# A change to a kernel

A Trainium2 kernel in raw Bass. Each change is traced through the code before it is run; then its result is given, and at the end why.

## The inputs

From the reference program:

~~~python
kernel_name = 'mk_sandwich_d2_jaxref_r8_0720e9'
~~~

The reference program's inputs, by name, type and shape:

~~~text
L0_attn_h: float32 [2, 512, 256]
L0_attn_wq: float32 [2048, 256]
L0_attn_bq: float32 [2048]
L0_attn_wk: float32 [2048, 256]
L0_attn_bk: float32 [2048]
L0_attn_wv: float32 [2048, 256]
L0_attn_bv: float32 [2048]
L0_attn_wo: float32 [256, 2048]
L0_attn_bo: float32 [256]
L0_attn_ln_g: float32 [256]
L0_attn_ln_b: float32 [256]
L0_ffn_gate_W_packed: int32 [2048, 128]
L0_ffn_gate_scales: float32 [2048, 8]
L0_ffn_up_W_packed: int32 [2048, 128]
L0_ffn_up_scales: float32 [2048, 8]
L0_ffn_down_W_packed: int32 [256, 1024]
L0_ffn_down_scales: float32 [256, 64]
L1_attn_W_qkv: float32 [768, 256]
L1_attn_W_out: float32 [256, 256]
L1_ffn_lut: float32 [16]
L1_ffn_gate_idx: int32 [688, 256]
L1_ffn_up_idx: int32 [688, 256]
L1_ffn_down_idx: int32 [256, 688]
~~~

## The kernel

This version passes the check below. Parts that the changes do not touch are left out, as marked.

~~~python
from contextlib import ExitStack
import concourse.bass as bass
from concourse import mybir
ALU = mybir.AluOpType
ACT = mybir.ActivationFunctionType
AX_X = mybir.AxisListType.X
F32 = mybir.dt.float32
F16 = mybir.dt.float16
BF16 = mybir.dt.bfloat16
FP8 = mybir.dt.float8e4
I32 = mybir.dt.int32
U16 = mybir.dt.uint16
U8 = mybir.dt.uint8
P = 128
B, S, D = 2, 512, 256
TPB = S // P
KC = D // P
# ... lines 18 to 21 left out
X_SCALE = 16.0
W_SCALE = 256.0
# ... lines 24 to 30 left out
LOWS_AT = {**{s: (s + 3,) for s in range(-1, GROUP - 3)}, **{s: (GROUP + i,) for i, s in enumerate(LATE_LOWS)}}
# ... lines 32 to 51 left out
FT = D // P
ATT_SCALE = 16.0
CUM_EPS = 1e-9
OUT1_SCALE = (D // 16) ** -0.5
FFN_SCALE = 1 / W_SCALE
ATT1_SCALE = OUT1_SCALE / (ATT_SCALE * W_SCALE)
# ... lines 58 to 66 stand in the diff
LOOKUPS = 2 * PAIRS
HIT_AT = {12: 0, 13: 1, 14: 2, 15: 3, 16: 4, 18: 5, 20: 6, 25: 7, 28: 8}
LOOKED_UP_AT = {14: 0, 15: 1, 16: 2, 17: 3, 18: 4, 19: 5, 24: 6, 31: 7, 32: 8}
CODES_AT = {9: 0, 11: 1, 13: 2, 14: 3, 15: 4, 16: 5, 19: 6, 21: 7, 26: 8}
GATE_PAIRS = -(-GU_COLS // 512)
UNIT = S // 2
A_UNITS = 2 * B
ROWS_OF = ((0, TPB), (TPB, 2 * TPB), (TPB, TPB + 2), (TPB + 2, 2 * TPB))
# ... lines 75 to 80 stand in the diff
SHIFTED = tuple(e for e in EVENTS if e[:2] in ((0, 0), (0, 1), (1, 0), (1, 2), (2, 0), (2, 2)))
COPIED = ((0, 0), (0, 1), (3, 0))
SUMS = ((0, 0), (0, 1), (1, 3), (3, 0), (2, 3), (3, 2), (3, 3))
ADDS = ((0, 1), (1, 0), (1, 2), (2, 0), (1, 3), (2, 2), (2, 3), (3, 0), (3, 2), (3, 3))
TURNS = ((0, 0), (0, 1), (1, 0), (1, 1))
HALF_TURNS = ((2, 0), (2, 1), (2, 2), (3, 0), (3, 1), (2, 3), (3, 2), (3, 3))
def sandwich(nc, x_in, per_head, bqT, bkT, bvT, bo, gT, bT, ropes, w1T, packed, scales, codes, lut, out):
    with ExitStack() as ctx:
        def sb(name, shape, dt):
            return ctx.enter_context(nc.sbuf_tensor(name, shape, dt))
        def sem(name):
            return ctx.enter_context(nc.semaphore(name))
        bank = [ctx.enter_context(nc.psum_tensor(f"bank{i}", [P, 512], F32)) for i in range(8)]
        acc_bank, row_bank, proj_bank, o_bank = bank[0:2], bank[2:6], bank[6], bank[7]
        S_bank, T_bank = row_bank[0:2], row_bank[2:4]
        x = sb("x", [P, B * TPB, D], F32)
        xa = sb("xa", [P, B * TPB, D], F32)
        nrm = sb("nrm", [P, B * TPB, D], F32)
# ... lines 99 to 111 left out
        xT = sb("xT", [P, 2, S], F32)
        stage = sb("stage", [P, 4, W_COLS], F32)
        xTh = sb("xTh", [P, KC, B * S], F16)
        xTl = sb("xTl", [P, KC, B * S], F16)
# ... lines 116 to 121 left out
        wh, wl = ([a[:, 4 * i:4 * i + 4, :].rearrange("p h n -> p (h n)") for i in range(4)] for a in (w_all_h, w_all_l))
# ... lines 123 to 125 left out
        bo_row = sb("bo_row", [P, D], F32)
        ln_g = sb("ln_g", [P, KC], F32)
        ln_b = sb("ln_b", [P, KC], F32)
        rope = sb("rope", [P, 2, S], F32)
        w1h = sb("w1h", [P, KC, DW], F16)
        w1l = sb("w1l", [P, KC, DW], F16)
# ... lines 132 to 135 left out
        w2dh = sb("w2dh", [P, DOWN_COLS], F16)
        w2dl = sb("w2dl", [P, DOWN_COLS], F16)
# ... lines 138 to 141 left out
        twice = sb("twice", [P, HALF], F32)
        spread = sb("spread", [P, LUT // 2, P], F16)
        turned = sb("turned", [P, 2, 4, S], F32)
        rr = sb("rr", [P, 2, S], F32)
        qkh = sb("qkh", [P, 2, 2, S], F16)
        qkl = sb("qkl", [P, 2, 2, S], F16)
        vh = sb("vh", [P, 2, S], F16)
        vl = sb("vl", [P, 2, S], F16)
# ... lines 150 to 154 left out
        pT = sb("pT", [P, 2, TPB, 2, S], F16)
        oh = sb("oh", [P, 2, S], F16)
        hot_more = sb("hot_more", [P, 2, 2, S], F16)
        ol = sb("ol", [P, 2, S], F16)
        gel = turned[:, 0, 0:2, :]
        inter = turned[:, 0, 2:4, :]
        spare = turned[:, 1, :, :]
        prob = pT[:, :, :, :, :].rearrange("p w k i n -> p (w k i n)").bitcast(F32).rearrange(
            "p (w k n) -> p w k n", w=2, n=S)
        row_parts = [parts[:, q * (q + 1) * P:(q + 1) * (q + 2) * P].rearrange("p (k i n) -> p k i n", i=2, n=P)
                     for q in range(TPB)]
        ih = [qkh[:, i, 0, :] for i in range(2)]
        il = [qkl[:, i, 0, :] for i in range(2)]
        G_bank, U_bank = S_bank, T_bank
# ... lines 169 to 172 left out
        def bits_of(pair):
            return bits[pair if pair < 2 else 2 + pair % 2]
# ... lines 175 to 183 left out
        firsts, lasts = slice(0, S, UNIT), slice(UNIT - 1, S, UNIT)
        atth = [parts[:, i * S:(i + 1) * S] for i in range(2)]
        attl = [parts[:, (2 + i) * S:(3 + i) * S] for i in range(2)]
        fh = [w.rearrange("p (c n) -> p c n", c=NIBBLES) for w in wh[0:3]]
        fl = [w.rearrange("p (c n) -> p c n", c=NIBBLES) for w in wl[0:3]]
# ... lines 189 to 199 left out
        s_idx = [sem(f"s_idx{i}") for i in range(4)]
        s_lut = sem("s_lut")
        d_bits = sem("d_bits")
        a_byte = sem("a_byte")
# ... lines 204 to 209 stand in the diff
        d_hot = sem("d_hot")
        t_lut = sem("t_lut")
        a_w2 = sem("a_w2")
        g_twice = sem("g_twice")
        d_entry = sem("d_entry")
        t_gate = sem("t_gate")
        t_up = sem("t_up")
        t_down = sem("t_down")
        a_gelu = sem("a_gelu")
        d_inter = sem("d_inter")
        a_ih = sem("a_ih")
        g_il = sem("g_il")
# ... lines 222 to 234 left out
        g_attl = sem("g_attl")
        t_out1 = sem("t_out1")
# ... lines 237 to 293 left out
        def of_head(h, w, c=0):
            o = w * D + c * DK
            n = D if w == 3 else DK
# ... lines 297 to 299 left out
        def q_piece(j):
            c0 = j // 3 * Q_COLS
            return j % 3, slice(c0, c0 + Q_COLS)
        def lookup(s):
            c0, n = CHUNKS[s // 2]
            rows = slice(s % 2 * HALF, (s % 2 + 1) * HALF)
            if c0 < GU_COLS:
                return c0, n, rows, wh[3][rows, c0:c0 + n], wl[3][rows, c0:c0 + n]
            return c0, n, rows, w2dh[rows, c0 - GU_COLS:c0 - GU_COLS + n], w2dl[rows, c0 - GU_COLS:c0 - GU_COLS + n]
# ... lines 309 to 312 left out
        def row_slice(part):
            return slice(*ROWS_OF[part])
# ... lines 315 to 329 left out
        def tokens(u):
            return slice(u * UNIT, (u + 1) * UNIT)
        def pieces_of(n):
            if RUN2 <= n < RUN3:
                unit, j = B + (n - RUN2) // RUN2_HALF, (n - RUN2) % RUN2_HALF
            elif n >= RUN4:
                unit, j = B + (n - RUN4) // RUN4_HALF, (n - RUN4) % RUN4_HALF
            else:
# ... lines 338 to 344 stand in the diff
            return o_bank if u < 2 and w else proj_bank
        def rotations(u, w):
            return 2 * u + w if u else 1
        def there(u):
# ... lines 349 to 360 left out
        def _(sp):
# ... lines 362 to 416 left out
            for s in range(LOOKUPS):
# ... lines 418 to 420 left out
                for h in range(2):
                    sp.dma_start(idx[h * HALF:(h + 1) * HALF, s % 4, 0:n], codes[rows, c0:c0 + n]).then_inc(s_idx[s % 4], 16)
# ... lines 423 to 428 left out
        def _(pool):
# ... lines 430 to 443 left out
            pool.tensor_tensor(twice[:, :], identf[:, 0:HALF], identf[:, HALF:P], ALU.add).then_inc(g_twice, 1)
            def low_w(j):
                pool.wait_ge(a_wh, j + 1)
                pool.tensor_tensor(w_low(j), stage[:, j % 4, :], w_high(j), ALU.subtract).then_inc(g_wl, 1)
# ... lines 448 to 454 left out
            def rotate(u):
                b, h, p = head(u)
                low, high = slice(0, HALF), slice(HALF, P)
# ... lines 458 to 467 left out
                for w, part in enumerate((low, high)[0:1 if u == 0 else 2]):
                    pool.tensor_tensor(rr[low, w, :], cos_a[part], sin_b[part], ALU.subtract)
                    pool.tensor_tensor(rr[high, w, :], cos_b[part], sin_a[part], ALU.add).then_inc(g_rot, 1)
            def low_qk(u):
# ... lines 472 to 475 left out
                for w in range(2):
                    pool.wait_ge(a_qkh, 2 * u + w + 1)
                    pool.tensor_tensor(qkl[:, p, w, :], rr[:, w, :], qkh[:, p, w, :], ALU.subtract).then_inc(g_qkl, 1)
# ... lines 479 to 487 left out
            def scaled(j):
                pool.wait_ge(d_bits, 2 * (j // 2) + 2)
                if j >= 3:
                    pool.wait_ge(d_fl, j - 2)
# ... lines 492 to 501 stand in the diff
                pool.wait_ge(d_phi, 2 * u + 2)
                if u:
                    pool.wait_ge(d_att, u)
                pool.tensor_tensor(den, rows, k_sum, ALU.mult).then_inc(g_den, 1)
                pool.wait_ge(d_cum, u + 1)
                pool.tensor_tensor(num, rows, kv_sum, ALU.mult).then_inc(g_num, 1)
# ... lines 508 to 515 left out
            def low_att(u):
# ... lines 517 to 519 left out
                pool.tensor_tensor(attl[u % 2], att, atth[u % 2], ALU.subtract).then_inc(g_attl, 1)
# ... lines 521 to 527 left out
            for m in range(M_TILES):
                low_inter(m)
# ... lines 530 to 535 left out
            for m in range(M_TILES):
                low_inter(RUN2 + m)
# ... lines 538 to 547 left out
                    rstd_of(1, 2, "y")
                    low_att(1)
                if m == 9:
                    rstd_of(1, 2, "x")
                if m == 10:
# ... lines 553 to 564 stand in the diff
                if m == 1:
                    rstd_of(2, 2, "y")
                if m == 2:
                    rstd_of(2, 2, "x")
                if m == 3:
# ... lines 570 to 572 left out
            for m in range(I_TILES):
                low_inter(RUN4 + m)
# ... lines 575 to 583 left out
        def _(act):
# ... lines 585 to 591 left out
            def normal_x0(b, what):
                i = 1 if what == "nrm" else 2 + b
                dst, done = (nrm, a_nrm0) if what == "nrm" else (xa, a_xa)
# ... lines 595 to 598 left out
                last.then_inc(done, 1)
            def normal(part, dst, src):
                return [act.activation(dst[i], src[i], ACT.Identity, scale=rstd[:, t:t + 1], bias=shift[:, t:t + 1])
                        for i, t in enumerate(rows_of(part))]
            def sums_of(phase, part):
                if (phase, part) in COPIED:
                    return [nrm[:, t, :] for t in rows_of(part)]
                if phase == 2:
                    return [side_bank[t // 2 % 2][:, t % 2 * D:t % 2 * D + D] for t in rows_of(part)]
                return [acc_bank[t // 2 % 2][:, t % 2 * D:t % 2 * D + D] for t in rows_of(part)]
            def normal_y(phase, part):
                act.wait_ge(d_shift, SHIFTED.index((phase, part, "y")) + 1)
                for i, last in enumerate(normal(part, [nrm[:, t, :] for t in rows_of(part)], sums_of(phase, part))):
# ... lines 612 to 616 left out
            def high_xT0(b, cs=range(KC)):
                for c in cs:
                    act.wait_ge(d_xT, place(b) * KC + c + 1)
                    act.activation(xTh[:, c, b * S:(b + 1) * S], xT[:, c, :], ACT.Copy).then_inc(a_xTh, 1)
            def high_w(j):
                act.wait_ge(s_w[j % 4], 16 * (j // 4 + 1))
                last = act.activation(w_high(j), stage[:, j % 4, :], ACT.Copy, scale=W_SCALE)
                if j >= HEADS:
                    last = act.activation(stage[:, j % 4, :], stage[:, j % 4, :], ACT.Copy, scale=W_SCALE)
# ... lines 626 to 659 left out
            def high_v(u):
                b, h, p = head(u)
                act.wait_ge(t_v, u + 1)
                act.activation(vh[:, p, :], o_bank[:, :], ACT.Copy, scale=1 / (X_SCALE * W_SCALE)).then_inc(a_vh, 1)
# ... lines 664 to 702 left out
            def spread_entry(e):
                act.wait_ge(d_lut, 3)
                act.wait_ge(g_twice, 1)
                act.activation(spread[:, e, 0:HALF], twice[:, :], ACT.Copy, scale=lut_own[:, e:e + 1])
                act.activation(spread[:, e, HALF:P], twice[:, :], ACT.Copy, scale=lut_rest[:, e:e + 1]).then_inc(a_lut, 1)
            def high_fp4(j):
                w, cols = q_piece(j)
                act.wait_ge(g_w32, NIBBLES * (j + 1))
                act.activation(fh[w][:, :, cols], w32[j % 3][:, :, :], ACT.Copy, scale=W_SCALE * FP4_AS_FP8).then_inc(a_fh, 1)
            def high_xT(phase, b, cs=range(KC)):
                for c in cs:
                    act.wait_ge(t_xT, TURNS.index((phase, b)) * KC + c + 1)
                    act.activation(xTh[:, c, b * S:(b + 1) * S], turn_bank(phase, b, c)[:, :], ACT.Copy, scale=X_SCALE).then_inc(a_xTh, 1)
            def high_half(phase, u):
                act.wait_ge(t_xT, half_turn(phase, u) + 1)
                act.activation(xTh[:, :, tokens(u)], half_bank(phase, u)[:, :].rearrange("p (c n) -> p c n", n=UNIT),
                               ACT.Copy, scale=X_SCALE).then_inc(a_xTh, 1)
            def to_idx16(pair):
                n = CHUNKS[pair][1]
                s = 2 * (pair % 2)
                for i in range(2):
                    act.wait_ge(s_idx[s + i], 32 * (pair // 2 + 1))
                if pair == 1:
                    act.wait_ge(d_bits, Q_PIECES)
                if pair >= 2:
                    act.wait_ge(d_hot, 2 * (pair - 1))
                act.activation(idx16[pair % 2][:, :, 0:n], idx[:, s:s + 2, 0:n], ACT.Copy).then_inc(a_idx16, 1)
            def looked_up(s):
                c0, n, rows, w_h, w_l = lookup(s)
                act.wait_ge(t_lut, s // 2 + 1)
                act.activation(w_h, side_bank[1 - s % 2][0:HALF, 0:n], ACT.Copy)
                act.activation(w_l, side_bank[1 - s % 2][HALF:P, 0:n], ACT.Copy).then_inc(a_w2, 1)
            def gate_of(n, func, rows=P):
                act.wait_ge(t_gate, n + 1)
                if n >= 2:
                    act.wait_ge(d_inter, n - 1)
                act.activation(gel[0:rows, n % 2, :], G_bank[n % 2][0:rows, :], func,
                               scale=1 / (X_SCALE * W_SCALE)).then_inc(a_gelu, 1)
            def gated(n, func, rows=P, between=lambda: None):
# ... lines 742 to 744 left out
                act.wait_ge(d_inter, n + 1)
                if n >= 2:
                    act.wait_ge(t_down, n - 1)
                act.activation(ih[n % 2][0:rows, :], inter[0:rows, n % 2, :], ACT.Copy).then_inc(a_ih, 1)
            def exponents(u):
                for w in range(2):
# ... lines 751 to 753 left out
                    act.activation(pos[:, w, :], qkv_bank(u, w)[:, :], ACT.Relu, scale=1 / (X_SCALE * W_SCALE))
                    act.activation(expo[:, w, :], qkv_bank(u, w)[:, :], ACT.Exp, scale=1 / (X_SCALE * W_SCALE)).then_inc(a_expo, 1)
# ... lines 756 to 859 left out
        def _(dve):
            for e in range(LUT // 2):
                for h in range(2):
                    dve.memset(entry[h * HALF:(h + 1) * HALF, e:e + 1], float(2 * e + h)).then_inc(d_entry, 1)
# ... lines 864 to 885 left out
            def shifted(phase, part, what):
                n, rows = event(phase, part, what), row_slice(part)
                dve.wait_ge(g_rstd, n + 1)
                dve.scalar_tensor_tensor(out=shift[:, rows], in0=mv[:, rows, 0], scalar=-1.0, in1=rstd[:, rows],
                                         op0=ALU.mult, op1=ALU.mult).then_inc(d_shift, 1)
# ... lines 891 to 922 left out
            def turned_x0(b, cs=range(KC)):
                for c in cs:
                    dve.wait_ge(t_xT, place(b) * KC + c + 1)
                    dve.tensor_scalar(xT[:, c, :], (proj_bank if b == OTHER else T_bank[c])[:, :], ln_g[:, c:c + 1], ln_b[:, c:c + 1],
                                      ALU.mult, ALU.add).then_inc(d_xT, 1)
            def low_xT0(b, cs=range(KC)):
                for c in cs:
                    dve.wait_ge(a_xTh, place(b) * KC + c + 1)
                    dve.tensor_tensor(xTl[:, c, b * S:(b + 1) * S], xT[:, c, :], xTh[:, c, b * S:(b + 1) * S],
                                      ALU.subtract).then_inc(d_xTl, 1)
# ... lines 933 to 949 left out
            for v in (ln_g, ln_b):
                dve.tensor_scalar(v[:, :], v[:, :], X_SCALE, None, ALU.mult).then_inc(d_vec, 1)
# ... lines 952 to 957 left out
            for v, scale in ((bias_v, P_SCALE), (bias_q, X_SCALE * W_SCALE), (bias_k, X_SCALE * W_SCALE)):
                dve.tensor_scalar(v[:, :], v[:, :], scale, None, ALU.mult).then_inc(d_vec, 1)
# ... lines 960 to 965 left out
            def unpacked(pair):
                r, low, high, sign = fields(pair)
                dve.wait_ge(a_byte, 2 * pair + 2)
                if pair >= 2:
                    dve.wait_ge(g_w32, 2 * NIBBLES * (pair - 1))
                dve.tensor_scalar(low, r, 2, 0x1C1C1C1C, ALU.logical_shift_left, ALU.bitwise_and)
                dve.tensor_scalar(sign, r, 4, -0x7F7F7F80, ALU.logical_shift_left, ALU.bitwise_and)
                dve.tensor_scalar(high, r, 2, 0x1C1C1C1C, ALU.logical_shift_right, ALU.bitwise_and).then_inc(d_bits, 1)
            def signed(pair):
                r, low, high, sign = fields(pair)
                dve.wait_ge(d_bits, 2 * pair + 1)
                dve.tensor_tensor(low, low, sign, ALU.bitwise_or)
                dve.scalar_tensor_tensor(out=high, in0=r, scalar=-0x7F7F7F80, in1=high,
# ... lines 979 to 984 left out
            def rotate(u, w):
# ... lines 986 to 992 left out
                dve.scalar_tensor_tensor(out=turned[:, p, 2 * w, :], in0=qk_bank(u, w)[:, :], scalar=bias, in1=rope[:, 0, :],
                                         op0=ALU.add, op1=ALU.mult)
                dve.scalar_tensor_tensor(out=turned[:, p, 2 * w + 1, :], in0=qk_bank(u, w)[:, :], scalar=bias, in1=rope[:, 1, :],
                                         op0=ALU.add, op1=ALU.mult).then_inc(d_rope, 1)
            def rotated_first():
                cos_a, sin_a, cos_b, sin_b = (turned[:, 0, i, :] for i in range(4))
                dve.wait_ge(d_rope, 2)
                dve.tensor_tensor(rr[0:HALF, 1, :], cos_a[HALF:P], sin_b[HALF:P], ALU.subtract)
                dve.tensor_tensor(rr[HALF:P, 1, :], cos_b[HALF:P], sin_a[HALF:P], ALU.add).then_inc(d_rot, 1)
# ... lines 1002 to 1005 left out
            def low_p(u, q):
                b, h, p = head(u)
                dve.wait_ge(a_ph, TPB * u + q + 1)
                dve.scalar_tensor_tensor(out=row_parts[q][:, :, 1, :],
                                         in0=row_bank[q][:, 0:(q + 1) * P].rearrange("p (k n) -> p k n", n=P),
                                         scalar=rscaled[:, p, q:q + 1], in1=row_parts[q][:, :, 0, :],
                                         op0=ALU.mult, op1=ALU.subtract).then_inc(d_pl, 1)
            def low_v(u):
                b, h, p = head(u)
                dve.wait_ge(a_vh, u + 1)
                dve.scalar_tensor_tensor(out=vl[:, p, :], in0=o_bank[:, :], scalar=1 / (X_SCALE * W_SCALE), in1=vh[:, p, :],
                                         op0=ALU.mult, op1=ALU.subtract).then_inc(d_vl, 1)
            def low_o(u):
                b, h, p = head(u)
                dve.wait_ge(a_oh, u + 1)
                dve.scalar_tensor_tensor(out=ol[:, p, :], in0=o_bank[:, :], scalar=bias_v[:, h:h + 1], in1=oh[:, p, :],
                                         op0=ALU.add, op1=ALU.subtract).then_inc(d_ol, 1)
            def step(s):
# ... lines 1024 to 1058 left out
                if s == GROUP + 1:
                    dve.wait_ge(t_op, GROUP)
                    dve.wait_ge(a_xa, place(FIRST) + 1)
                    for t in rows_of(FIRST):
                        last = dve.scalar_tensor_tensor(out=xa[:, t, :], in0=row_tile(acc_bank, t), scalar=1 / (P_SCALE * W_SCALE),
                                                        in1=xa[:, t, :], op0=ALU.mult, op1=ALU.add)
# ... lines 1065 to 1079 left out
            def row_tile(banks, t):
                return banks[t // 2 % 2][:, t % 2 * D:t % 2 * D + D]
            def block_out(phase, part):
                if (phase, part) in COPIED:
                    return row_tiles(nrm, part)
                return [row_tile(side_bank if phase == 2 else acc_bank, t) for t in rows_of(part)]
            def take_sums(phase, part, scale):
                for t in rows_of(part):
                    if phase:
                        last = dve.tensor_scalar(nrm[:, t, :], row_tile(acc_bank, t), scale, None, ALU.mult)
                    else:
                        last = dve.scalar_tensor_tensor(out=nrm[:, t, :], in0=row_tile(acc_bank, t), scalar=scale,
                                                        in1=xa[:, t, :], op0=ALU.mult, op1=ALU.add)
# ... lines 1093 to 1115 left out
            def attention_sums(b):
                dve.wait_ge(t_op, UNITS if b == FIRST else DONE)
                dve.wait_ge(g_res, B * TPB)
                take_sums(0, b, 1 / (P_SCALE * W_SCALE))
            def low_fp4(j):
                w, cols = q_piece(j)
                dve.wait_ge(a_fh, j + 1)
                dve.scalar_tensor_tensor(out=fl[w][:, :, cols], in0=w32[j % 3][:, :, :], scalar=W_SCALE * FP4_AS_FP8,
                                         in1=fh[w][:, :, cols], op0=ALU.mult, op1=ALU.subtract).then_inc(d_fl, 1)
            def low_xT(phase, b, cs=range(KC)):
                for c in cs:
                    dve.wait_ge(a_xTh, TURNS.index((phase, b)) * KC + c + 1)
                    dve.scalar_tensor_tensor(out=xTl[:, c, b * S:(b + 1) * S], in0=turn_bank(phase, b, c)[:, :], scalar=X_SCALE,
                                             in1=xTh[:, c, b * S:(b + 1) * S],
                                             op0=ALU.mult, op1=ALU.subtract).then_inc(d_xTl, 1)
            def low_half(phase, u):
                dve.wait_ge(a_xTh, half_turn(phase, u) + 1)
                dve.scalar_tensor_tensor(out=xTl[:, :, tokens(u)],
                                         in0=half_bank(phase, u)[:, :].rearrange("p (c n) -> p c n", n=UNIT), scalar=X_SCALE,
                                         in1=xTh[:, :, tokens(u)], op0=ALU.mult, op1=ALU.subtract).then_inc(d_xTl, 1)
            def lut_halves():
                dve.wait_ge(s_lut, 16)
                dve.wait_ge(g_twice, 1)
                for h in range(2):
                    rows = slice(h * HALF, (h + 1) * HALF)
                    last = dve.tensor_scalar(lut_own[rows, :], lut_row[rows, h:LUT:2], W_SCALE, None, ALU.mult)
# ... lines 1142 to 1145 left out
                dve.tensor_tensor(lut_rest[:, :], lut_own[:, :], lut_h[:, :], ALU.subtract).then_inc(d_lut, 1)
            def entries_hit(pair, part):
                n = CHUNKS[pair][1]
                if part == 0:
                    dve.wait_ge(a_idx16, pair + 1)
                    if pair == 0:
                        dve.wait_ge(d_fl, Q_PIECES)
                if pair >= 2:
                    dve.wait_ge(t_lut, pair - 1)
# ... lines 1155 to 1168 stand in the diff
                    dve.wait_ge(g_num, u - 1)
                dve.scalar_tensor_tensor(out=phi[u % 2][:, w, :], in0=expo[:, w, :], scalar=1.0, in1=pos[:, w, :],
                                         op0=ALU.min, op1=ALU.add).then_inc(d_phi, 1)
            def weighted(u):
                dve.wait_ge(t_qkv, 3 * u + 3)
                dve.wait_ge(d_phi, 2 * u + 1)
                dve.scalar_tensor_tensor(out=kv, in0=qkv_bank(u, 2)[:, :], scalar=ATT_SCALE / (X_SCALE * W_SCALE),
                                         in1=phi[u % 2][:, 0, :], op0=ALU.mult, op1=ALU.mult).then_inc(d_kv, 1)
                dve.wait_ge(d_kv, u + 1)
            def running_sums(u):
# ... lines 1179 to 1187 left out
                dve.tensor_tensor_scan(k_sum, ones, keys, 0.0, ALU.mult, ALU.add).then_inc(d_ksum, 1)
                if u:
                    dve.wait_ge(g_num, u)
                dve.tensor_tensor_scan(kv_sum, ones, kv, 0.0, ALU.mult, ALU.add).then_inc(d_cum, 1)
# ... lines 1192 to 1196 left out
            def attend(u):
# ... lines 1198 to 1201 left out
                dve.tensor_tensor(att, num, den, ALU.mult).then_inc(d_att, 1)
# ... lines 1203 to 1214 left out
            product_of(0)
# ... lines 1216 to 1224 left out
            for m in range(M_TILES):
                if m:
                    product_of(m)
# ... lines 1228 to 1243 left out
                if m == 12:
                    dve.memset(ones[:, 0:UNIT], 1.0).then_inc(d_ones, 1)
                    dve.memset(ones[:, UNIT:UNIT + 1], 0.0).then_inc(d_ones, 1)
                    dve.memset(ones[:, UNIT + 1:S], 1.0).then_inc(d_ones, 1)
            for m in range(M_TILES):
                product_of(RUN2 + m)
                if m == 0:
                    dve.wait_ge(t_down, RUN2)
                    spread_of(1, 0, "y", block_out(1, 0))
                    entries_hit(HIT_AT[RUN2 + m], 0)
                    shifted(1, 0, "y")
                    entries_hit(HIT_AT[RUN2 + m], 1)
# ... lines 1256 to 1259 left out
                if m == 2:
                    hits_beside(RUN2 + m)
# ... lines 1262 to 1264 left out
                if m == 4:
                    hits_beside(RUN2 + m)
# ... lines 1267 to 1280 left out
                if m == 8:
                    dve.wait_ge(t_down, RUN2 + RUN2_HALF)
# ... lines 1283 to 1286 left out
                if m == 9:
                    added(1, 2)
                    spread_of_x(1, 2)
                    entries_hit(HIT_AT[RUN2 + m], 0)
                    shifted(1, 2, "x")
                    entries_hit(HIT_AT[RUN2 + m], 1)
# ... lines 1293 to 1300 left out
                if m == 12:
                    shifted(2, 0, "x")
                    hits_beside(RUN2 + m)
# ... lines 1304 to 1310 left out
                    running_sums(2)
                if m == 15:
                    inverted(2)
                    attend(2)
# ... lines 1315 to 1321 stand in the diff
                    add(1, 3)
                    spread_of_x(1, 3)
                if m == 1:
                    norm(1, 3)
# ... lines 1326 to 1341 left out
            for m in range(I_TILES):
                product_of(RUN4 + m)
                if m == 0:
                    dve.wait_ge(t_out1, 4)
                    spread_of(2, 3, "y", block_out(2, 3))
                    dve.wait_ge(t_down, RUN4)
# ... lines 1348 to 1356 left out
                if m == 4:
                    add(3, 0)
                    dve.wait_ge(t_down, RUN4 + RUN4_HALF)
# ... lines 1360 to 1362 left out
            dve.wait_ge(t_down, RUN4 + I_TILES)
# ... lines 1364 to 1366 left out
        def _(pe):
            def product(dst, lhs, rhs, start, stop, skip=False):
                terms = ((lhs[0], rhs[0]), (lhs[0], rhs[1]), (lhs[1], rhs[0]))
                for i, (l, r) in enumerate(terms):
                    last = pe.matmul(dst, l, r, start=start and i == 0, stop=stop and i == 2, skip_group_check=skip)
                return last
            pe.wait_ge(g_ident, 3)
            def turn_norm0(b, cs=range(KC)):
# ... lines 1375 to 1395 left out
            def scores(u, q):
# ... lines 1397 to 1405 left out
                product(row_bank[q][:, 0:n], qs, ks, True, False)
                pe.matmul(row_bank[q][:, q * P:n], identb[:, :], maskb[:, :], start=False, stop=True).then_inc(t_S, 1)
            def project(u, w):
# ... lines 1409 to 1413 left out
                if w == 1 and u - 2 in X0_TURN_AT:
                    pe.wait_ge(d_xT, KC + X0_TURN_AT[u - 2] + 1)
                if u == GROUP and w == 0:
                    pe.wait_ge(d_xTl, 2 * KC)
                if is_new(u) and w == 0:
                    lows_done(h)
                for c in range(KC):
                    ws = of_head(h, w, c)
                    xs = [a[:, c, b * S:(b + 1) * S] for a in (xTh, xTl)]
                    if u == 0 and w == 0:
                        pe.wait_ge(d_xTl, c + 1)
                    last = product(qk_bank(u, w)[:, :], ws, xs, c == 0, c == KC - 1)
                last.then_inc(t_proj, 1)
            def project_v(u):
# ... lines 1428 to 1432 left out
                for t in range(TPB):
                    for c in range(KC):
                        xs = [a[:, c, b * S + t * P:b * S + (t + 1) * P] for a in (xTh, xTl)]
                        ws = of_head(h, 2, c)
                        last = product(o_bank[:, t * P:(t + 1) * P], xs, ws, c == 0, c == KC - 1)
                last.then_inc(t_v, 1)
            def weigh(u):
# ... lines 1440 to 1443 left out
                for k in range(TPB):
                    vs = [a[:, p, k * P:(k + 1) * P] for a in (vh, vl)]
                    ps = [pT[:, p, k, i, k * P:S] for i in range(2)]
                    last = product(o_bank[:, k * P:S], vs, ps, k == 0, k == TPB - 1)
                last.then_inc(t_pv, 1)
            def out_project(u):
                b, h, p = head(u)
                pe.wait_ge(d_ol, u + 1)
                for t in range(TPB):
                    os_ = [a[:, p, t * P:(t + 1) * P] for a in (oh, ol)]
                    ws = of_head(h, 3)
                    last = product(acc_bank[t // 2][:, t % 2 * D:t % 2 * D + D], os_, ws, False, False, skip=True)
                last.then_inc(t_op, 1)
            def step(s):
# ... lines 1458 to 1473 left out
                if s == UNITS - 1:
                    pe.wait_ge(d_rope, 2 * UNITS)
                    turn_norm(1, 0, even_odd, (0,))
                if s == UNITS:
# ... lines 1478 to 1490 stand in the diff
                    weigh(s - 1)
            def open_sums(banks=acc_bank):
                for a in banks:
                    pe.matmul(a[:, :], identb[:, :], zerob[:, :], start=True, stop=False, skip_group_check=True)
            def turn_norm(phase, b, cols, cs=range(KC)):
# ... lines 1496 to 1500 left out
            def turn_half(phase, u):
# ... lines 1502 to 1505 left out
                for c in range(KC):
                    for t in range(2):
                        last = pe.transpose(half_bank(phase, u)[:, c * UNIT + t * P:c * UNIT + (t + 1) * P],
# ... lines 1509 to 1514 left out
            def even_odd(c):
                return slice(c, D, NIBBLES)
            def look_up(pair):
                pe.wait_ge(a_lut, LUT // 2)
                if pair:
                    pe.wait_ge(a_w2, 2 * pair)
                n = CHUNKS[pair][1]
                for e in range(LUT // 2):
                    if e % 4 == 0:
                        pe.wait_ge(d_hot, 2 * pair + e // 4 + 1)
                    for i in range(2):
                        last = pe.matmul(side_bank[1 - i][:, 0:n], spread[:, e, :], hot[pair % 2][e][:, i, 0:n],
                                         start=e == 0, stop=e == LUT // 2 - 1)
                last.then_inc(t_lut, 1)
            def project1(u, i):
                w = (1, 0, 2)[i]
                for f in range(FT):
                    o = (w * FT + f) * P
                    for c in range(KC):
                        last = product(qkv_bank(u, i)[:, f * UNIT:(f + 1) * UNIT], [a[:, c, o:o + P] for a in (w1h, w1l)],
                                       x_parts(tokens(u), c), c == 0, c == KC - 1)
                last.then_inc(t_qkv, 1)
            def out_project1(u):
                pe.wait_ge(g_attl, u + 1)
                for t in range(2):
                    for f in range(FT):
                        o = f * UNIT + t * P
                        ws = [a[:, f, 3 * D:4 * D] for a in (w1h, w1l)]
# ... lines 1543 to 1562 stand in the diff
                for i, m in enumerate(tiles):
# ... lines 1564 to 1572 stand in the diff
                    pe.wait_ge(ready, n + 1)
                    for i, m in enumerate(tiles):
# ... lines 1575 to 1583 stand in the diff
                    if b == 0 and m % 4 == 0 and c == 0:
                        pe.wait_ge(d_fl, m // 4 * 3 + w + 1)
                    if w < 2:
                        return [f[w][:, c, m * P:(m + 1) * P] for f in (fh, fl)]
                    return [f[2][:, m % NIBBLES, m // NIBBLES * D:(m // NIBBLES + 1) * D] for f in (fh, fl)]
                return weights
# ... lines 1590 to 1600 stand in the diff
                    turn_norm(1, 1, even_odd)
                if k in (29, 31):
                    pe.wait_ge(d_xTl, B * len(TURNS))
                    look_up((k - 29) // 2)
            def beside_second(k):
                if k in (1, 3, 5, 7):
                    look_up(2 + k // 2)
                if k == 8:
                    pe.wait_ge(a_w2, 12)
# ... lines 1610 to 1632 left out
                if k == 19:
                    pe.wait_ge(a_w2, 14)
# ... lines 1635 to 1656 left out
            def beside_third(k):
                if k == 1:
                    look_up(8)
                if k == 3:
                    pe.wait_ge(a_w2, LOOKUPS)
# ... lines 1662 to 1674 left out
                    turn_half(3, 2)
            def beside_fourth(k):
                if k == 1:
                    pe.wait_ge(d_kv, 4)
# ... lines 1679 to 1727 stand in the diff
    import concourse.bacc as bacc
    from concourse.bass_utils import run_bass_kernel_spmd
    a = {k: np.asarray(v) for k, v in inputs.items()}
    f32 = np.float32
    theta = f32(1.0) / np.power(f32(10000.0), np.arange(0, DK, 2, dtype=f32) / f32(DK))
    angle = (np.arange(S, dtype=np.float32)[None, :] * np.concatenate([theta, theta])[:, None]).astype(np.float64)
    scale = np.where(np.arange(DK)[:, None] < DK // 2, 1.0 / np.sqrt(DK), 1.0) / (X_SCALE * W_SCALE)
    ropes = np.stack([np.cos(angle) * scale, np.sin(angle) * scale]).astype(np.float32)
    def by_half(q, k):
        halves = np.stack([a.reshape(HEADS, NIBBLES, DK // NIBBLES, -1) for a in (q, k)], axis=2)
        return halves[:, 0].reshape(HD, -1), halves[:, 1].reshape(HD, -1)
    w_first, w_second = by_half(a["L0_attn_wq"], a["L0_attn_wk"])
    def of_heads(w):
        return w.T.reshape(KC, P, HEADS, DK).transpose(2, 1, 0, 3).reshape(HEADS, P, D)
    per_head = np.concatenate([of_heads(w) for w in (w_first, w_second, a["L0_attn_wv"])]
                              + [a["L0_attn_wo"].T.reshape(HEADS, P, D)], axis=2)
    b_first, b_second = by_half(a["L0_attn_bq"], a["L0_attn_bk"])
    def by_hidden(w):
        rows = w.shape[0]
# ... lines 1747 to 1754 stand in the diff
        "bqT": b_first.reshape(HEADS, DK).T, "bkT": b_second.reshape(HEADS, DK).T,
        "bvT": a["L0_attn_bv"].reshape(HEADS, DK).T, "bo": a["L0_attn_bo"],
        "gT": a["L0_attn_ln_g"].reshape(KC, P).T, "bT": a["L0_attn_ln_b"].reshape(KC, P).T,
        "ropes": ropes,
        "w1T": np.concatenate([a["L1_attn_W_qkv"].T, a["L1_attn_W_out"].T], axis=1),
        "packed": np.stack([by_hidden(a["L0_ffn_gate_W_packed"].T), by_hidden(a["L0_ffn_up_W_packed"].T),
                            by_row(a["L0_ffn_down_W_packed"].T, P)]),
        "scales": np.repeat(np.stack([by_hidden(a["L0_ffn_gate_scales"].T), by_hidden(a["L0_ffn_up_scales"].T),
                                      by_row(a["L0_ffn_down_scales"].T, P // Q_ROWS)]), Q_ROWS, axis=1),
        "codes": np.concatenate([by_row(gate_up, P), by_row(down, P)], axis=1),
        "lut": a["L1_ffn_lut"],
    }
    arrays = {f"in_{k}": np.ascontiguousarray(v) for k, v in arrays.items()}
    nc = bacc.Bacc("TRN2", target_bir_lowering=False, num_devices=1)
    args = [nc.dram_tensor(k, v.shape, mybir.dt.from_np(v.dtype), kind="ExternalInput").ap() for k, v in arrays.items()]
    args.append(nc.dram_tensor("out", (B, S, D), F32, kind="ExternalOutput").ap())
    sandwich(nc, *args)
    return run_bass_kernel_spmd(nc, [arrays], core_ids=[0]).results[0]["out"]
~~~

## The check

Each version is built for the chip and then run in the instruction-level simulator with its race detector on. The run must end, and the outputs must be finite and agree with the reference within bounds. A version can fail by a data race, a semaphore race, a deadlock, NaN or inf, wrong values, a read of memory that it has not written, or a refusal by the build. The simulator fills memory that was never written with NaN and refuses most reads of bytes that still belong to an earlier tile.

## Change 1, to the kernel above

~~~diff
--- before.py
+++ after.py
@@ -58,9 +58,12 @@
 INTER = 688
 I_TILES = -(-INTER // P)
 LUT = 16
-GU_COLS = KC * 2 * INTER
+FULL = INTER // P * P
+C_COLS = 2 * FULL + P
+GU_COLS = KC * C_COLS
 DOWN_COLS = I_TILES * D
 HALF = P // 2
+REST = INTER - FULL
 CHUNKS = tuple((c, min(512, GU_COLS - c)) for c in range(0, GU_COLS, 512)) + tuple(
     (GU_COLS + c, 512) for c in range(0, DOWN_COLS, 512))
 PAIRS = len(CHUNKS)
@@ -75,6 +78,8 @@
 RUN1, RUN2, RUN3, RUN4 = 0, M_TILES, B * M_TILES, B * M_TILES + I_TILES
 RUN2_HALF = M_TILES // 2
 RUN4_HALF = I_TILES // 2
+JOINT = (RUN3 + I_TILES - 1, RUN4 + RUN4_HALF - 1, RUN4 + I_TILES - 1)
+JOINT_PAIRS = (FULL * 2 // 512, (C_COLS + FULL * 2) // 512)
 EVENTS = ((0, 0, "y"), (0, 0, "x"), (0, 1, "y"), (0, 1, "x"), (1, 0, "y"), (1, 0, "x"), (1, 2, "y"), (1, 2, "x"),
           (2, 0, "y"), (2, 0, "x"), (1, 3, "y"), (1, 3, "x"), (2, 2, "y"), (2, 2, "x"), (2, 3, "y"), (2, 3, "x"),
           (3, 0, "y"), (3, 2, "y"), (3, 3, "y"))
@@ -204,6 +209,8 @@
         a_fh = sem("a_fh")
         d_fl = sem("d_fl")
         g_w32 = sem("g_w32")
+        g_pads = sem("g_pads")
+        g_own = sem("g_own")
         d_lut = sem("d_lut")
         a_lut = sem("a_lut")
         a_idx16 = sem("a_idx16")
@@ -338,7 +345,13 @@
                 return (n - (n >= RUN3) * RUN3,), slice(0, S), range(TPB)
             return (2 * j, 2 * j + 1), tokens(unit), range(2 * unit, 2 * unit + 2)
         def i_rows(m):
-            return min(P, INTER - m * P)
+            return P if m < I_TILES - 1 else HALF
+        def ups(n):
+            return n + 1 - (n >= JOINT[0])
+        def hidden_columns(n):
+            if n not in JOINT:
+                return slice(0, S), None
+            return (None, slice(0, S)) if n < RUN4 else (slice(0, UNIT), slice(UNIT, S))
         block = ctx.enter_context(nc.Block())
         STEPS = range(-2, UNITS + 2)
         def qk_bank(u, w):
@@ -492,10 +505,27 @@
                 for c in range(NIBBLES):
                     code = bits_of(j // 2)[:, c, j % 2, :].bitcast(FP8)
                     pool.tensor_tensor(w32[j % 3][:, c, :], code, scl[:, j % 4, :], ALU.mult).then_inc(g_w32, 1)
-            def low_inter(n, rows=P):
+            def low_inter(n):
                 pool.wait_ge(a_ih, n + 1)
-                pool.tensor_tensor(il[n % 2][0:rows, :], inter[0:rows, n % 2, :], ih[n % 2][0:rows, :],
-                                   ALU.subtract).then_inc(g_il, 1)
+                own, joint = hidden_columns(n)
+                low, high = slice(0, HALF), slice(HALF, P)
+                if own is not None:
+                    last = pool.tensor_tensor(il[n % 2][:, own], inter[:, n % 2, own], ih[n % 2][:, own], ALU.subtract)
+                if joint is not None:
+                    pool.wait_ge(g_il, n)
+                    if own is not None:
+                        last.then_inc(g_own, 1)
+                        pool.wait_ge(g_own, 1 + (n == JOINT[-1]))
+                    last = pool.tensor_tensor(ih[n % 2][high, joint], inter[low, n % 2, joint], ih[n % 2][low, joint], ALU.subtract)
+                last.then_inc(g_il, 1)
+                if joint is not None:
+                    pool.wait_ge(g_il, n + 1)
+            def clear_pads(pair):
+                pool.wait_ge(a_w2, 2 * pair + 2)
+                o = pair // 3 * C_COLS + 2 * FULL
+                for w in (wh[3], wl[3]):
+                    pads = w[:, o:o + P].rearrange("p (i n) -> p i n", n=HALF)[:, :, REST:HALF]
+                    pool.memset(pads, 0.0).then_inc(g_pads, 1)
             def weights_of(u):
                 rows = phi[u % 2][:, 1, :]
                 pool.wait_ge(d_ksum, u + 1)
@@ -553,12 +583,15 @@
                     rstd_of(2, 0, "y")
                 if m == 11:
                     rstd_of(2, 0, "x")
+                if m == 6:
+                    for pair in JOINT_PAIRS:
+                        clear_pads(pair)
                 if m == 14:
                     weights_of(2)
             for m in range(I_TILES):
                 if m == 0:
                     low_att(2)
-                low_inter(RUN3 + m, i_rows(m))
+                low_inter(RUN3 + m)
                 if m == 0:
                     rstd_of(1, 3, "y")
                     rstd_of(1, 3, "x")
@@ -1155,14 +1188,21 @@
                 for e in range(4 * part, 4 * part + 4):
                     last = dve.tensor_scalar(hot[pair % 2][e][:, :, 0:n], idx16[pair % 2][:, :, 0:n], entry[:, e:e + 1], None, ALU.is_equal)
                 last.then_inc(d_hot, 1)
-            def product_of(n, rows=P):
+            def product_of(n):
                 dve.wait_ge(a_gelu, n + 1)
-                dve.wait_ge(t_up, n + 1)
                 if n >= 2:
                     dve.wait_ge(g_il, n - 1)
-                dve.scalar_tensor_tensor(out=inter[0:rows, n % 2, :], in0=U_bank[n % 2][0:rows, :],
-                                         scalar=1 / (X_SCALE * W_SCALE), in1=gel[0:rows, n % 2, :],
-                                         op0=ALU.mult, op1=ALU.mult).then_inc(d_inter, 1)
+                own, joint = hidden_columns(n)
+                if own is not None:
+                    dve.wait_ge(t_up, ups(n))
+                    last = dve.scalar_tensor_tensor(out=inter[:, n % 2, own], in0=U_bank[n % 2][:, own],
+                                                    scalar=1 / (X_SCALE * W_SCALE), in1=gel[:, n % 2, own],
+                                                    op0=ALU.mult, op1=ALU.mult)
+                if joint is not None:
+                    last = dve.scalar_tensor_tensor(out=inter[0:HALF, n % 2, joint], in0=G_bank[n % 2][HALF:P, joint],
+                                                    scalar=1 / (X_SCALE * W_SCALE), in1=gel[0:HALF, n % 2, joint],
+                                                    op0=ALU.mult, op1=ALU.mult)
+                last.then_inc(d_inter, 1)
             def feature(u, w):
                 dve.wait_ge(a_expo, 2 * u + w + 1)
                 if u >= 2:
@@ -1315,7 +1355,7 @@
             for m in range(I_TILES):
                 if m == 3:
                     feature(3, 0)
-                product_of(RUN3 + m, i_rows(m))
+                product_of(RUN3 + m)
                 if m == 0:
                     dve.wait_ge(t_down, RUN3)
                     spread_of(1, 3, "y", block_out(1, 3))
@@ -1478,13 +1518,13 @@
                     pe.wait_ge(d_xTl, TURNS.index((1, 0)) * KC + 1)
                     turn_norm(1, 0, even_odd, (1,))
                 if s == UNITS + 1:
-                    gate_up(0, fp4_weights(0), whole, beside_first, 0, (1,))
+                    gate_up(0, fp4_weights(0), beside_first, 0, (1,))
                 if there(s - 2):
                     out_project(s - 2)
                 if s == UNITS:
                     pe.wait_ge(d_pl, TPB * UNITS)
                     pe.wait_ge(d_xTl, (TURNS.index((1, 0)) + 1) * KC)
-                    gate_up(0, fp4_weights(0), whole, beside_first, 0, (0,))
+                    gate_up(0, fp4_weights(0), beside_first, 0, (0,))
                 if there(s + 2):
                     project(s + 2, 1)
                 if there(s - 1):
@@ -1543,20 +1583,22 @@
                         last = product(out_bank(u)[:, t * D:(t + 1) * D], [a[u % 2][:, o:o + P] for a in (atth, attl)], ws,
                                        f == 0, f == FT - 1)
                 last.then_inc(t_out1, 1)
-            def gate_up(n, weights, rows, beside, k, ws=(0, 1)):
+            def gate_up(n, weights, beside, k, ws=(0, 1)):
                 tiles, columns, _ = pieces_of(n)
                 width = S // len(tiles)
                 for w in ws:
                     banks, done = ((G_bank, t_gate), (U_bank, t_up))[w]
                     if n >= 2:
-                        pe.wait_ge((a_gelu, d_inter)[w], n - 1)
-                    for i, m in enumerate(tiles):
+                        pe.wait_ge(d_inter if w or n - 2 in JOINT else a_gelu, n - 1)
+                    own = [(i, m) for i, m in enumerate(tiles) if w == 0 or n not in JOINT or m < I_TILES - 1]
+                    for i, m in own:
                         for c in range(KC):
-                            last = product(banks[n % 2][0:rows(m), i * width:(i + 1) * width], weights(w, m, c),
+                            last = product(banks[n % 2][:, i * width:(i + 1) * width], weights(w, m, c),
                                            x_parts(columns, c), c == 0, c == KC - 1)
-                    last.then_inc(done, 1)
+                    if own:
+                        last.then_inc(done, 1)
                     beside(k + w)
-            def down(n, weights, rows):
+            def down(n, weights):
                 tiles, _, row_tiles = pieces_of(n)
                 width = S // len(tiles)
                 pe.wait_ge(g_il, n + 1)
@@ -1564,9 +1606,14 @@
                     ws = weights(2, m, 0)
                     for j, t in enumerate(row_tiles):
                         o = i * width + j * P
-                        hs = [a[n % 2][0:rows(m), o:o + P] for a in (ih, il)]
-                        last = product(acc_bank[t // 2 % 2][:, t % 2 * D:t % 2 * D + D], hs, ws, False, False, skip=True)
+                        hs = [a[n % 2][:, o:o + P] for a in (ih, il)]
+                        to = acc_bank[t // 2 % 2][:, t % 2 * D:t % 2 * D + D]
+                        last = joint_product(to, hs[0], ws) if n in JOINT and m == I_TILES - 1 else product(to, hs, ws, False, False, skip=True)
                 last.then_inc(t_down, 1)
+            def joint_product(to, both, ws):
+                for w in ws:
+                    last = pe.matmul(to, both, w, start=False, stop=False, skip_group_check=True)
+                return last
             def last_down(n, weights):
                 tiles, _, row_tiles = pieces_of(n)
                 for hidden, terms, ready in ((ih, (0, 1), a_ih), (il, (0,), g_il)):
@@ -1575,9 +1622,12 @@
                         ws = weights(2, m, 0)
                         for j, t in enumerate(row_tiles):
                             o = i * UNIT + j * P
-                            for term in terms:
-                                last = pe.matmul(acc_bank[t // 2 % 2][:, t % 2 * D:t % 2 * D + D], hidden[n % 2][0:i_rows(m), o:o + P],
-                                                 ws[term], start=False, stop=False, skip_group_check=True)
+                            to = acc_bank[t // 2 % 2][:, t % 2 * D:t % 2 * D + D]
+                            if m < I_TILES - 1:
+                                for term in terms:
+                                    last = pe.matmul(to, hidden[n % 2][:, o:o + P], ws[term], start=False, stop=False, skip_group_check=True)
+                            elif hidden is il:
+                                last = joint_product(to, ih[n % 2][:, o:o + P], ws)
                 last.then_inc(t_down, 1)
             def fp4_weights(b):
                 def weights(w, m, c):
@@ -1590,11 +1640,11 @@
             def table_weights(b):
                 def weights(w, m, c):
                     if w < 2:
-                        o = (c * 2 + w) * INTER + m * P
-                        return [a[:, o:o + i_rows(m)] for a in (wh[3], wl[3])]
+                        o = c * C_COLS + (w * FULL + m * P if m < I_TILES - 1 else 2 * FULL)
+                        return [a[:, o:o + P] for a in (wh[3], wl[3])]
                     if b == 0 and m % 2 == 0:
                         pe.wait_ge(a_w2, 2 * (GATE_PAIRS + m // 2 + 1))
-                    return [a[0:i_rows(m), m * D:(m + 1) * D] for a in (w2dh, w2dl)]
+                    return [a[:, m * D:(m + 1) * D] for a in (w2dh, w2dl)]
                 return weights
             def beside_first(k):
                 if k == 25:
@@ -1679,49 +1729,48 @@
                     out_project1(3)
                 if k == 5:
                     turn_half(3, 3)
-            def whole(m):
-                return P
             open_sums()
             for s in STEPS:
                 step(s)
             for m in range(M_TILES):
                 if m:
-                    gate_up(RUN1 + m, fp4_weights(0), whole, beside_first, 2 * m)
+                    gate_up(RUN1 + m, fp4_weights(0), beside_first, 2 * m)
                 if m == 1:
                     pe.wait_ge(d_acc, SUMS.index((0, 1)) + 1)
                     open_sums()
                 if m:
-                    down(RUN1 + m - 1, fp4_weights(0), whole)
+                    down(RUN1 + m - 1, fp4_weights(0))
             pe.wait_ge(g_wl, lows_before(W_PIECES)[1])
             for m in range(M_TILES):
-                gate_up(RUN2 + m, fp4_weights(1), whole, beside_second, 2 * m)
+                gate_up(RUN2 + m, fp4_weights(1), beside_second, 2 * m)
                 if m == 1:
                     pe.wait_ge(a_y, y_halves(1, 0) + 1)
                     open_sums(acc_bank[0:1])
                 if m == 1 + RUN2_HALF:
                     pe.wait_ge(a_y, y_halves(1, 0) + 2)
                     open_sums(acc_bank[1:2])
-                down(RUN2 + m - 1, fp4_weights(m > 0), whole)
+                down(RUN2 + m - 1, fp4_weights(m > 0))
             turned_half(3, 1)
             pe.wait_ge(a_w2, 2 * GATE_PAIRS)
+            pe.wait_ge(g_pads, 2 * len(JOINT_PAIRS))
             for m in range(I_TILES):
-                gate_up(RUN3 + m, table_weights(0), i_rows, beside_third, 2 * m)
+                gate_up(RUN3 + m, table_weights(0), beside_third, 2 * m)
                 if m == 1:
                     pe.wait_ge(a_y, y_halves(1, 2) + 1)
                     pe.wait_ge(d_acc, SUMS.index((1, 3)) + 1)
                     open_sums()
-                down(RUN3 + m - 1, table_weights(0) if m else fp4_weights(1), i_rows if m else whole)
+                down(RUN3 + m - 1, table_weights(0) if m else fp4_weights(1))
             turned_half(3, 2)
             for m in range(I_TILES):
                 if m == RUN4_HALF:
                     turned_half(3, 3)
-                gate_up(RUN4 + m, table_weights(1), i_rows, beside_fourth, 2 * m)
+                gate_up(RUN4 + m, table_weights(1), beside_fourth, 2 * m)
                 if m == 1:
                     pe.wait_ge(d_acc, SUMS.index((3, 0)) + 1)
                     open_sums(acc_bank[0:1])
                 if m == 1 + RUN4_HALF:
                     open_sums(acc_bank[1:2])
-                down(RUN4 + m - 1, table_weights(m > 0), i_rows)
+                down(RUN4 + m - 1, table_weights(m > 0))
             last_down(RUN4 + I_TILES - 1, table_weights(1))
 def kernel(**inputs):
     import numpy as np
@@ -1747,8 +1796,10 @@
         return w.reshape(rows, MLP // (NIBBLES * P), P, NIBBLES).transpose(0, 1, 3, 2).reshape(rows, MLP)
     def by_row(w, rows):
         return w.reshape(-1, rows, w.shape[1]).transpose(1, 0, 2).reshape(rows, -1)
-    gate_up = np.concatenate([a["L1_ffn_gate_idx"].T, a["L1_ffn_up_idx"].T], axis=1)
-    down = np.concatenate([a["L1_ffn_down_idx"].T, np.zeros((I_TILES * P - INTER, D), a["L1_ffn_down_idx"].dtype)])
+    gate, up, down = (a[f"L1_ffn_{k}_idx"].T for k in ("gate", "up", "down"))
+    pad = np.zeros((D, HALF - REST), gate.dtype)
+    gate_up = np.concatenate([gate[:, :FULL], up[:, :FULL], gate[:, FULL:], pad, up[:, FULL:], pad], axis=1)
+    down = np.concatenate([down, pad.T, down[FULL:], pad.T])
     arrays = {
         "x": a["L0_attn_h"],
         "per_head": per_head,
~~~

### Trace

1. Hunks in order.
- Constants: FULL, C_COLS, REST, and a new GU_COLS, which feeds CHUNKS.
- JOINT and JOINT_PAIRS are added.
- Semaphores g_pads and g_own are added.
- i_rows(5) becomes 64; ups and hidden_columns are new.
- Pool: low_inter writes ih high rows from low rows; clear_pads zeroes parts of wh[3] and wl[3], called at m == 6.
- DVE: product_of splits, and reads G_bank[HALF:P] for joint columns.
- PE: gate_up, down, joint_product, last_down, table_weights; the `whole` argument goes; a g_pads wait is added.
- Host: new column order of gate_up, duplicated last rows of down.

2. Numbers. INTER = 688 gives I_TILES = 6, FULL = 640, REST = 48, C_COLS = 1408, GU_COLS = 2816. The HIT_AT and `m == 15` lines put M_TILES at 16, so RUN3 = 32, RUN4 = 38, RUN4_HALF = 3, JOINT = (37, 40, 43). The gate chunks are five of 512 and one of 256, six as before (2752 also gave six). The down chunks are three, so PAIRS is 9 and the hard-coded tables LOOKED_UP_AT and HIT_AT still fit. The last gate chunk grows from 192 to 256 columns, under the 512 already used in idx, idx16, hot and side_bank. wh[3] spans as many columns as fh's two halves of 2048, so 2816 fits.

3. Host layout. gate_up has 640 + 640 + 48 + 16 + 48 + 16 = 1408 columns over 256 rows; by_row gives 128 x 2816 with c stepping C_COLS. table_weights uses `o = c * C_COLS + (w * FULL + m * P if m < I_TILES - 1 else 2 * FULL)`: m = 0 gives 0 or 640, m = 4 ends at 640 or 1280, m = 5 gives 1280..1407, holding gate 48, pad, up 48, pad. down is 688 + 16 + 48 + 16 = 768 rows, six tiles. `pad` is (256, 16) and pad.T is (16, 256), so the shapes concatenate. Tile 5 of down holds the same 64 rows twice.

4. Pad codes are 0, which looks up lut[0], possibly nonzero. Does that leak? clear_pads(2): wait a_w2 >= 6, o = 0 + 1280, inside chunk 2 (1024..1535). clear_pads(5): wait a_w2 >= 12, o = 1408 + 1280 = 2688, inside chunk 5 (2560..2815). looked_up increments once per half, after writing both w_h and w_l, so 2*pair+2 covers both halves of the partitions. The view [:, :, 48:64] hits both pads. There are four memsets and four increments, and PE waits `g_pads, 2 * len(JOINT_PAIRS)` = 4 before n = 32. Gate and up pads are thus zero and the hidden pad rows are act(gate = 0) * 0 = 0, so the pad rows of down need only be finite, and they are table values.

5. Can the m == 6 wait block? The pool loop is RUN2, n = 22. LOOKED_UP_AT has pair 5 at 19, and PE issues look_up(5) at k = 7, m = 3. Both lie before the a_ih value that low_inter(22) has already awaited. No cycle with the PE wait at RUN3 follows.

6. PE gate_up trips. n = 36: ordinary, t_gate and t_up reach 37. n = 37, w = 0: tile 5 writes G_bank[1] on 128 rows, gate in 0..63, up in 64..127; t_gate 38. w = 1: own is empty, no increment, and `last` is not touched; beside still runs. n = 38: t_up 38. n = 40: w = 0 tiles 4 and 5 at columns 0 and 256; w = 1 only tile 4, t_up 40. ups(38) = 38, ups(40) = 40, ups(43) = 43: equal to the counts. n = 37 waits on no t_up and reads no U_bank. Any other t_up wait would stand in left-out lines; none is printed.

7. Reuse of G_bank. DVE now reads G_bank[n % 2] for n = 37, 40, 43. For n = 39 and n = 42 `d_inter if w or n - 2 in JOINT` waits 38 and 41, after that read. ACT's gate_of read is finished before DVE's, by `dve.wait_ge(a_gelu, n + 1)`, so the two engines never meet in the bank. n = 43 has no successor.

8. product_of operand legality. in0 is PSUM at partition 64, in1 is SBUF at partition 0, output at 0, 64 partitions. The Trainium skill's VectorE page says the back end refuses differing starts among SBUF inputs only, and a hang needs two SBUF tensor inputs; here there is one. One PSUM tensor input is within the PSUM page's rule. The output goes to SBUF.

9. Is gel right? For n = 37 gate_of with 64 rows writes gel[0:64]. The ACT call lines are left out; with either 64 or 128 rows the needed rows are written. For n = 40 the high rows of the joint columns become func(up), finite and unread.

10. ACT's ih copy at n = 40 covers inter[64:128, 0, 256:512], which DVE no longer writes. Stale bytes there come from n = 38, finite and ordered; at n = 43 from n = 41. ACT thus puts old values in ih high rows, which pool then overwrites.

11. low_inter, n = 37: wait a_ih 38, wait g_il 37 (reached by n = 36), write ih[1][64:128] from inter low minus ih low, g_il 38, then wait 38. n = 40: own writes il[0][:, 0:256]; g_il 40 is held; g_own becomes 1, wait 1; joint write; g_il 41. n = 43: g_own 2, wait 2. The late then_inc on `last` lands on the own instruction since `last` is rebound afterwards. Core skew on Pool is what the g_own wait covers. Both inputs start at 0 and output at 64, a move rotate already makes on Pool through `rr[high, w, :]` from `low` parts.

12. Overwrites of ih. ACT's copy waits t_down n - 1 before writing, and pool waits a_ih, so down(35) is finished before pool writes at n = 37. ACT at n = 39 waits t_down 38, which follows down(37), which waited g_il 38. DVE at n = 39 waits g_il 38 before rewriting inter[1]. All ordered.

13. down for tile 5: joint_product multiplies ih's 128 rows (high part, low part) by w2dh then w2dl. The duplicated rows yield (h + l)(wh + wl), complete. Offsets: n = 40, i = 1, o = 256 and 384, the joint columns. il there is sliced but not read. down(37) runs at RUN4 m = 0 with table_weights(0), and m = 5 is covered by the a_w2 wait of tile 4.

14. last_down, n = 43: the first pass on a_ih uses tile 4 only, columns 0..255, while pool writes columns 256..511 of ih, disjoint. The second pass on g_il 44 does il of tile 4 and the joint tile. t_down rises once.

15. Signatures: every printed gate_up, down, low_inter and product_of call matches the new definitions; no printed use of `whole` remains.

16. Weighing: no fault was found. The riskiest new access is DVE's read of G_bank[HALF:P] after the gate copy, closed by `pe.wait_ge(d_inter if w or n - 2 in JOINT else a_gelu, n - 1)`. Next is pool's write into ih, closed by the g_il wait in down. What remains is hidden ACT row arguments and hidden t_up waits. The forecast is that the version passes.

Verdict before the run: it passes the check (chance of passing: 86 in 100).

### Result

The version passed the check. It also gave the right result on a Trainium2 chip.

## Why change 1 passed

A near version failed with a data race:

~~~text
RaceCondition: Serialization hazard (Pool instruction with Q7 core 0 writing SBUF partitions 64-79 then Pool instruction with Q7 core 4 writing SBUF partitions 64-79): the earlier instruction is Pool instruction #321 and engine Pool is only synchronized with Pool instructions through #320 when the current instruction issues; two Q7 cores both reading, or both writing, the same 16 SBUF partitions at the same time can corrupt data and hang the Pool engine (seen on trn2 hardware). Make the Pool engine wait for the earlier instruction's completion before it issues the current one.
Earlier instruction:
[cut]
~~~

From that version to this one:

~~~diff
--- before.py
+++ after.py
@@ -519,4 +519,6 @@
                     last = pool.tensor_tensor(ih[n % 2][high, joint], inter[low, n % 2, joint], ih[n % 2][low, joint], ALU.subtract)
                 last.then_inc(g_il, 1)
+                if joint is not None:
+                    pool.wait_ge(g_il, n + 1)
             def clear_pads(pair):
                 pool.wait_ge(a_w2, 2 * pair + 2)
~~~

In low_inter the joint subtract reads partitions 0–63 and writes `ih[n % 2][high, joint]`, partitions 64–127. The message supplies the rule: two Q7 cores both reading or both writing the same 16 partitions must be separated by a completion wait. Counted from the operand's start, core 0 writes partitions 64–79 here. In an instruction that starts at partition 0 and spans all 128, core 4 does.

The near version lacks only `if joint is not None: pool.wait_ge(g_il, n + 1)` after the increment. Its message has core 0 writing 64–79 in instruction #321, then core 4 writing there, with Pool synchronized only through #320. Instruction #321 is likely a joint subtract; which n, and which Pool instruction follows, are not printed. The added wait holds the next Pool instruction until the joint one completes.

The opposite order is covered before the write. `pool.wait_ge(g_il, n)` covers the preceding low_inter. At n = 40 and 43, `pool.wait_ge(g_own, 1 + (n == JOINT[-1]))` covers the own subtract. The GPSIMD page agrees that consecutive Pool instructions are no barrier between cores.

The version passed in the simulator and gave the right result on the chip; the near version on a chip is not run.

The trace in hindsight. The forecast was right. Step 11 came nearest: it listed both waits before the joint write and "then wait 38" after it. It tied core skew only to g_own and never said what the trailing wait prevents, though that line alone separates this version from the failing one. Step 16 named the G_bank read as the riskiest access instead; that read is ordered by the quoted d_inter wait.

Step 5 rests on left-out ACT lines, step 9 on left-out gate_of calls, and step 10 on the left-out rows of the ACT copy. The pass settles the doubts over hidden t_up waits and hidden ACT row arguments.

To carry over. When a Pool instruction's output starts at another partition than the full-height ones around it, work out the cores from each operand's start and check for a completion wait both before it and before the next Pool instruction.
